# A change to a kernel

A Trainium2 kernel in Tile for eight cores. Each change is traced through the code before it is run; then its result is given, and at the end why.

## The inputs

The reference program's inputs, by name, type and shape, before any split over the cores:

~~~text
x: bfloat16 [64, 256, 256]
adj: bfloat16 [64, 256, 256]
L0_gnn_w_se: bfloat16 [3, 256]
L0_gnn_b_se: bfloat16 [3]
L0_gnn_conv1_w: bfloat16 [256, 256, 1]
L0_gnn_bn1_g: bfloat16 [256]
L0_gnn_bn1_b: bfloat16 [256]
L0_gnn_bn1_m: bfloat16 [256]
L0_gnn_bn1_v: bfloat16 [256]
L0_gnn_conv2_w: bfloat16 [256, 256, 17]
L0_gnn_bn2_g: bfloat16 [256]
L0_gnn_bn2_b: bfloat16 [256]
L0_gnn_bn2_m: bfloat16 [256]
L0_gnn_bn2_v: bfloat16 [256]
L0_gnn_w_msg: bfloat16 [256, 256]
L0_gnn_b_msg: bfloat16 [256]
L0_gnn_w_ih: bfloat16 [768, 512]
L0_gnn_b_ih: bfloat16 [768]
L0_gnn_w_hh: bfloat16 [768, 256]
L0_gnn_b_hh: bfloat16 [768]
L1_gnn_W_rel: bfloat16 [256, 256]
L1_gnn_b_rel: bfloat16 [256]
L1_gnn_W_root: bfloat16 [256, 256]
L1_gnn_ln_gamma: bfloat16 [256]
L1_gnn_ln_beta: bfloat16 [256]
~~~

## The kernel

This version passes the check below.

~~~python
from concourse import mybir, bass
from concourse.libnrt import PhysicalAddress, get_dma_mask_from_physical, logical_to_physical_core_id
from concourse.masks import make_identity
FP = mybir.dt.float32
BF = mybir.dt.bfloat16
I32 = mybir.dt.int32
ACT = mybir.ActivationFunctionType
OP = mybir.AluOpType
NB = 8
G = 4
EPS = 1e-5
def input_shard_spec():
    ax = ("core_a", "core_b", "hbm")
    return {"x": (ax, None, None), "adj": (ax, None, None)}
def kernel(tc, ins, outs):
    nc = tc.nc
    out = outs[0]
    groups = [list(range(8))]
    from contextlib import ExitStack
    es = ExitStack()
    with es:
        cst = es.enter_context(tc.sbuf_pool(name="cst", bufs=1))
        wk = es.enter_context(tc.sbuf_pool(name="wk", bufs=2))
        ps = es.enter_context(tc.psum_pool(name="ps", bufs=4))
        tmp_es = ExitStack()
        tmp = tmp_es.enter_context(tc.sbuf_pool(name="tmp", bufs=1))
        def mmt(shape, dt=FP):
            return ps.tile(shape, dt, name="mm", tag="mm", bufs=8)
        def cvt(shape):
            return mmt(shape)
        ident = cst.tile([128, 128], BF, name="ident")
        make_identity(nc, ident[:])
        xn = cst.tile([128, NB, 2, 256], BF, name="xn")
        an = tmp.tile([128, NB, 2, 256], BF, name="an")
        def load_nodes(eng, dst, src, b0, b1):
            eng.dma_start(out=dst[:, b0:b1].rearrange("q b t d -> q b (t d)"),
                          in_=src[b0:b1].rearrange("b (q t) d -> q b (t d)", t=2))
        def load_rows(eng, w, nt, cols, name):
            t = tmp.tile([128, nt, cols], BF, name=name)
            eng.dma_start(out=t[:], in_=w.rearrange("(t p) c -> p t c", p=128))
            return t
        prow = [cst.tile([16, 128], BF, name=f"prow{i}") for i in range(2)]
        pre = ["L0_gnn_"] * 10 + ["L1_gnn_"] * 2
        names = ["bn1_g", "bn1_b", "bn1_m", "bn1_v", "bn2_g", "bn2_b", "bn2_m", "bn2_v",
                 "b_ih", "b_hh", "ln_gamma", "ln_beta"]
        def load_params(eng, which, i):
            r = 0
            for n in which:
                src = ins[pre[n] + names[n]]
                k = src.shape[0] // 128
                eng.dma_start(out=prow[i][r:r + k, :], in_=src.rearrange("(k p) -> k p", p=128))
                r += k
        c2n = tmp.tile([128, 2, 256 * 17], BF, name="c2n")
        sen = cst.tile([3, 256], BF, name="sen")
        bse = cst.tile([128, 3], BF, name="bse")
        bmsg = cst.tile([128, 256], BF, name="bmsg")
        brel = cst.tile([128, 256], BF, name="brel")
        nc.vector.memset(bmsg[:], 0.0)
        nc.vector.memset(brel[:], 0.0)
        E = mybir.EngineType
        with tc.manual_schedule(engines={E.SP, E.Activation}):
            load_nodes(nc.sync, xn, ins["x"], 0, 2)
            load_params(nc.scalar, range(8), 0)
            c1n = load_rows(nc.sync, ins["L0_gnn_conv1_w"].rearrange("o i k -> o (i k)"), 2, 256, "c1n")
            load_nodes(nc.sync, xn, ins["x"], 2, 4)
            msn = load_rows(nc.sync, ins["L0_gnn_w_msg"], 2, 256, "msn")
            load_nodes(nc.sync, an, ins["adj"], 0, 4)
            c2src = ins["L0_gnn_conv2_w"].rearrange("(t p) i k -> t p (i k)", p=128)
            nc.sync.dma_start(out=c2n[:, 0, :], in_=c2src[0])
            nc.sync.dma_start(out=c2n[:, 1, :], in_=c2src[1])
            nc.gpsimd.dma_start(out=sen[:], in_=ins["L0_gnn_w_se"][:, :])
            nc.gpsimd.dma_start(out=bmsg[0:1, :], in_=ins["L0_gnn_b_msg"].rearrange("(o d) -> o d", o=1))
            nc.gpsimd.dma_start(out=bse[:], in_=ins["L0_gnn_b_se"][:].partition_broadcast(128))
            load_nodes(nc.sync, xn, ins["x"], 4, 8)
            load_nodes(nc.sync, an, ins["adj"], 4, 8)
            ihn = load_rows(nc.sync, ins["L0_gnn_w_ih"], 6, 512, "ihn")
            hhn = load_rows(nc.sync, ins["L0_gnn_w_hh"], 6, 256, "hhn")
            reln = load_rows(nc.sync, ins["L1_gnn_W_rel"], 2, 256, "reln")
            rootn = load_rows(nc.sync, ins["L1_gnn_W_root"], 2, 256, "rootn")
            load_params(nc.gpsimd, range(8, 12), 1)
            nc.gpsimd.dma_start(out=brel[0:1, :], in_=ins["L1_gnn_b_rel"].rearrange("(o d) -> o d", o=1))
        one_row = cst.tile([128, 128], BF, name="one_row")
        nc.vector.memset(one_row[:], 0.0)
        nc.vector.memset(one_row[0:1, :], 1.0)
        nident = cst.tile([128, 128], BF, name="nident")
        nc.vector.tensor_scalar_mul(nident[:], ident[:], -1.0)
        ones_c = cst.tile([128, 1], BF, name="ones_c")
        nc.vector.memset(ones_c[:], 1.0)
        def rsqrt(out_, v, n):
            t = wk.tile([128, n], FP, name="nt", tag=f"nt{n}", bufs=2)
            nc.vector.tensor_scalar(out_.bitcast(I32), v.bitcast(I32), -0.5, 1597463007.0, OP.mult, OP.add)
            for _ in range(3):
                nc.vector.tensor_mul(t[:], out_, out_)
                nc.vector.scalar_tensor_tensor(t[:], t[:], -0.5, v, OP.mult, OP.mult)
                nc.vector.scalar_tensor_tensor(out_, t[:], 1.5, out_, OP.add, OP.mult)
        pc = cst.tile([128, 32], FP, name="pc")
        bns = cst.tile([128, 8], FP, name="bns")
        gb = cst.tile([128, 8], FP, name="gb")
        def params_bn():
            pp = mmt([128, 16], BF)
            nc.tensor.transpose(pp[:], prow[0][:], ident[0:16, 0:16])
            nc.vector.tensor_copy(pc[:, 0:16], pp[:])
            tmp4 = cst.tile([128, 4], FP, name="tmp4")
            for k in range(2):
                nc.vector.tensor_scalar_add(tmp4[:, 2 * k:2 * k + 2], pc[:, 8 * k + 6:8 * k + 8], EPS)
            rs4 = cst.tile([128, 4], FP, name="rs4")
            rsqrt(rs4[:], tmp4[:], 4)
            for k in range(2):
                nc.vector.tensor_mul(bns[:, 2 * k:2 * k + 2], rs4[:, 2 * k:2 * k + 2], pc[:, 8 * k:8 * k + 2])
                nc.vector.tensor_mul(tmp4[:, 2 * k:2 * k + 2], bns[:, 2 * k:2 * k + 2], pc[:, 8 * k + 4:8 * k + 6])
                nc.vector.tensor_sub(bns[:, 4 + 2 * k:6 + 2 * k], pc[:, 8 * k + 2:8 * k + 4], tmp4[:, 2 * k:2 * k + 2])
        def params_rest():
            pp = mmt([128, 16], BF)
            nc.tensor.transpose(pp[:], prow[1][:], ident[0:16, 0:16])
            nc.vector.tensor_copy(pc[:, 16:32], pp[:])
            nc.vector.tensor_add(gb[:, 0:4], pc[:, 16:20], pc[:, 22:26])
            nc.vector.tensor_scalar_mul(gb[:, 0:4], gb[:, 0:4], 0.5)
            nc.vector.tensor_scalar_mul(gb[:, 4:6], pc[:, 26:28], 0.5)
            nc.vector.tensor_copy(gb[:, 6:8], pc[:, 20:22])
        evac_n = [0]
        def evac(dst, src, eng=None):
            evac_n[0] += 1
            if eng is nc.vector or (eng is None and evac_n[0] % 2):
                nc.vector.tensor_copy(dst, src)
            else:
                nc.scalar.copy(dst, src)
        xT = cst.tile([128, 2, NB, 256], BF, name="xT")
        aT = cst.tile([128, 2, NB, 256], BF, name="aT")
        def transpose_nodes(dst, src, b, strided):
            p = mmt([128, 2, 2, 2, 128], BF)
            for bb in range(2):
                for t in range(2):
                    for k in range(2):
                        if strided:
                            s = src[:, b + bb, t, k:256:2]
                        else:
                            s = src[:, b + bb, t, k * 128:(k + 1) * 128]
                        nc.tensor.transpose(p[:, k, bb, t, :], s, ident[:])
            evac(dst[:, :, b:b + 2, :], p[:].rearrange("p k b t n -> p k b (t n)"), nc.vector)
        def transpose_w(dst, src, nt, nk):
            per = max(1, 8 // nt)
            for k0 in range(0, nk, per):
                kn = min(per, nk - k0)
                p = mmt([128, per, nt, 128], BF)
                for k in range(kn):
                    for t in range(nt):
                        nc.tensor.transpose(p[:, k, t, :], src[:, t, (k0 + k) * 128:(k0 + k + 1) * 128], ident[:])
                evac(dst[:, k0:k0 + kn, :], p[:, 0:kn].rearrange("p k t n -> p k (t n)"))
                yield
        c1T = cst.tile([128, 2, 256], BF, name="c1T")
        msT = cst.tile([128, 2, 256], BF, name="msT")
        seT = cst.tile([128, 2, 3], BF, name="seT")
        flt = wk.tile([128, 37, 2, 256], BF, name="flt", tag="flt", bufs=1)
        w2 = flt[:, 0:17]
        f12, f21, f23, f32_, f22 = [flt[:, 17 + 4 * j:21 + 4 * j] for j in range(5)]
        w16 = w2[:, 16]
        def taps(k):
            return w2[:, k:k + 13:4]
        def direct(k, n):
            return [w2[:, k + 4 * j] for j in range(n)]
        def comb(f, five):
            return [f[:, j] for j in range(4)] + ([w16] if five else [])
        filt = {(1, 1): direct(0, 5), (1, 2): comb(f12, True), (1, 3): direct(2, 4),
                (2, 1): comb(f21, True), (2, 2): comb(f22, True), (2, 3): comb(f23, False),
                (3, 1): direct(1, 4), (3, 2): comb(f32_, False), (3, 3): direct(3, 4)}
        def prep_conv2():
            c2v = c2n[:].rearrange("p t (i k) -> p t i k", k=17)
            for ot in range(2):
                nc.vector.tensor_scalar(c2n[:, ot, :], c2n[:, ot, :], bns[:, 2 + ot:3 + ot], None, OP.mult)
                for k0 in (0, 2, 1, 3, 16):
                    nk = 4 if k0 < 4 else 1
                    p = mmt([128, 4, 2, 128], BF)
                    for j in range(nk):
                        for it in range(2):
                            nc.tensor.transpose(p[:, j, it, :], c2v[:, ot, it * 128:(it + 1) * 128, k0 + 4 * j], ident[:])
                    evac((taps(k0) if nk == 4 else w2[:, 16:17])[:, :, :, ot * 128:(ot + 1) * 128], p[:, 0:nk])
                    if ot == 1 and k0 == 2:
                        nc.vector.tensor_add(f12[:], taps(0), taps(2))
                    yield
            nc.gpsimd.tensor_add(f32_[:], taps(1), taps(3))
            nc.vector.tensor_add(f21[:], taps(0), taps(1))
            nc.vector.tensor_add(f23[:], taps(2), taps(3))
            nc.vector.tensor_add(f22[:], f21[:], f23[:])
        ihT = cst.tile([128, 4, 768], BF, name="ihT")
        hhT = cst.tile([128, 2, 768], BF, name="hhT")
        relw = cst.tile([128, 2, 256], BF, name="relw")
        rootw = cst.tile([128, 2, 256], BF, name="rootw")
        crow = cst.tile([128, 4, 256], BF, name="crow")
        def prep_rest():
            params_rest()
            yield
            yield from transpose_w(hhT, hhn, 6, 2)
            yield from transpose_w(ihT, ihn, 6, 4)
            for k in range(2):
                nc.vector.tensor_scalar(relw[:, k, :], reln[:, k, :], pc[:, 28 + k:29 + k], None, OP.mult)
                nc.vector.tensor_scalar(rootw[:, k, :], rootn[:, k, :], pc[:, 28 + k:29 + k], None, OP.mult)
            bsel = tmp.tile([128, 2, 2, 128], BF, name="bsel")
            nc.gpsimd.memset(bsel[:], 0.0)
            osel = tmp.tile([128, 128], BF, name="osel")
            nc.gpsimd.memset(osel[:], 0.0)
            nc.gpsimd.memset(crow[:], 0.0)
            for q in range(4):
                for k in range(2):
                    nc.gpsimd.tensor_copy(bsel[:, 0, k, 32 * q + 13:32 * q + 14], pc[:, 30 + k:31 + k])
                    nc.gpsimd.tensor_copy(bsel[:, 1, k, 32 * q + 14:32 * q + 15], pc[:, 30 + k:31 + k])
                nc.gpsimd.memset(osel[0:1, 32 * q + 14:32 * q + 15], 1.0)
            yield
            pcr = mmt([128, 256])
            for k in range(2):
                nc.tensor.matmul(pcr[:], bsel[:, 0, k, :], reln[:, k, :], start=(k == 0), stop=False)
                nc.tensor.matmul(pcr[:], bsel[:, 1, k, :], rootn[:, k, :], start=False, stop=False)
            nc.tensor.matmul(pcr[:], osel[:], brel[:], start=False, stop=True)
            for q in range(4):
                nc.vector.tensor_copy(crow[32 * q:32 * q + 32, q, :], pcr[32 * q:32 * q + 32, :])
            yield
        xcv = cst.tile([128, 2, NB, 256], BF, name="xcv")
        xnm = cst.tile([128, 2, NB, 256], BF, name="xnm")
        hp = [cst.tile([128, 2, G, 4, 68], BF, name=f"hp{g}") for g in range(NB // G)]
        lrTs = {}
        sqs = {}
        def conv1(g, first=False):
            b0 = g * G
            h = hp[g]
            nc.gpsimd.memset(h[:, :, :, :, 0:2], 0.0)
            nc.gpsimd.memset(h[:, :, :, :, 66:68], 0.0)
            for b in range(b0, b0 + G, 2):
                transpose_nodes(xT, xn, b, False)
                yield
            if first:
                yield from transpose_w(c1T, c1n, 2, 2)
                params_bn()
                yield from transpose_w(msT, msn, 2, 2)
                psp = mmt([128, 2, 4], BF)
                for k in range(2):
                    nc.tensor.transpose(psp[:, k, 0:3], sen[:, k * 128:(k + 1) * 128], ident[0:3, 0:3])
                nc.vector.tensor_copy(seT[:], psp[:, :, 0:3])
                yield
            for b in range(b0, b0 + G, 2):
                for ot in range(2):
                    p = mmt([128, 512])
                    for k in range(2):
                        nc.tensor.matmul(p[:], c1T[:, k, ot * 128:(ot + 1) * 128], xT[:, k, b:b + 2, :],
                                         start=(k == 0), stop=(k == 1))
                    nc.scalar.activation(h[:, ot, b - b0:b - b0 + 2, :, 2:66].rearrange("p b (t e) m -> p (b t) e m", e=2),
                                         p[:].rearrange("p (x m e) -> p x e m", e=2, m=64), ACT.Relu,
                                         bias=bns[:, 4 + ot:5 + ot], scale=bns[:, ot:ot + 1])
                yield
        def seqs(g, u):
            h = hp[g]
            sq = sqs.setdefault(g, {})
            P = [h[:, :, :, c, :].rearrange("p i b m -> p (i b) m") for c in (0, 2, 1, 3)]
            ve, po = nc.vector, nc.gpsimd
            def seq(name, a, bb, la, lb, n, eng, tag=None):
                s = wk.tile([128, 2, G, 68], BF, name="s" + name, tag="s" + (tag or name), bufs=1)
                v = s[:].rearrange("p i b m -> p (i b) m")
                eng.tensor_sub(v[:, :, 0:n], a[:, :, la:la + n], bb[:, :, lb:lb + n])
                sq[name] = s
                return v
            if u == 1:
                d = seq("d01", P[0], P[1], 0, 0, 68, ve, "d")
                v2 = seq("12", P[2], P[3], 0, 0, 68, ve)
                seq("11", d, v2, 0, 0, 68, ve)
                seq("13", d, v2, 1, 0, 67, po)
            elif u == 3:
                d = seq("d12", P[1], P[2], 0, 0, 68, po, "d")
                v2 = seq("32", P[3], P[0], 0, 1, 67, ve)
                seq("31", d, v2, 0, 0, 67, ve)
                seq("33", d, v2, 1, 0, 67, po)
            else:
                sq["22"] = h[:, :, :, 3, :]
                seq("21", P[1], P[3], 0, 0, 68, po)
                seq("23", P[1], P[3], 1, 0, 67, po)
        def message(g):
            b0 = g * G
            ve, po = nc.vector, nc.gpsimd
            lr = wk.tile([128, 2, 2, G, 32], BF, name="lr", tag="lr", bufs=2)
            nc.gpsimd.memset(lr[:], 0.0)
            sp = mmt([128, 2, G, 4])
            for t in range(2):
                for b in range(G):
                    for k in range(2):
                        nc.tensor.matmul(sp[:, t, b, 0:3], xT[:, k, b0 + b, t * 128:(t + 1) * 128], seT[:, k, :],
                                         start=(k == 0), stop=(k == 1))
            s32 = wk.tile([128, 2 * G, 4], FP, name="sml", tag="sml", bufs=2)
            spv = sp[:].rearrange("p t b c -> p (t b) c")
            nc.vector.tensor_tensor(s32[:, :, 0:3], spv[:, :, 0:3],
                                    bse[:].unsqueeze(1).to_broadcast([128, 2 * G, 3]), OP.add)
            yield
            L = lr[:, 0].rearrange("p t b c -> p (t b) c")
            R = lr[:, 1].rearrange("p t b c -> p (t b) c")
            po.tensor_copy(R[:, :, 0:3], s32[:, :, 0:3])
            po.tensor_copy(R[:, :, 6:9], s32[:, :, 0:3])
            po.tensor_sub(R[:, :, 3:6], s32[:, :, 0:3], R[:, :, 0:3])
            po.tensor_scalar_mul(L[:, :, 0:3], R[:, :, 0:3], -2.0)
            po.tensor_scalar_mul(L[:, :, 3:6], R[:, :, 0:3], -2.0)
            po.tensor_scalar_mul(L[:, :, 6:9], R[:, :, 3:6], -2.0)
            ss = wk.tile([128, 2 * G, 4], FP, name="ss", tag="ss", bufs=2)
            ve.tensor_mul(ss[:, :, 0:3], s32[:, :, 0:3], s32[:, :, 0:3])
            ve.tensor_reduce(ss[:, :, 3:4], ss[:, :, 0:3], mybir.AxisListType.X, OP.add)
            ve.tensor_copy(L[:, :, 9:10], ss[:, :, 3:4])
            ve.tensor_sub(L[:, :, 10:11], ss[:, :, 3:4], L[:, :, 9:10])
            ve.tensor_copy(R[:, :, 11:13], L[:, :, 9:11])
            po.memset(L[:, :, 11:13], 1.0)
            po.memset(L[:, :, 14:15], 1.0)
            po.memset(R[:, :, 9:11], 1.0)
            for b in range(b0, b0 + G, 2):
                transpose_nodes(aT, an, b, True)
                yield
            sp2 = mmt([128, 2, G, 1])
            for t in range(2):
                for b in range(G):
                    for k in range(2):
                        nc.tensor.matmul(sp2[:, t, b, :], aT[:, k, b0 + b, t * 128:(t + 1) * 128], ones_c[:],
                                         start=(k == 0), stop=(k == 1))
            nc.vector.tensor_copy(L[:, :, 13:14], sp2[:].rearrange("p t b c -> p (t b) c"))
            def msgs(b):
                msg = wk.tile([128, 2, 256], BF, name="msg", tag="msg", bufs=2)
                p = mmt([128, 2, 256])
                for t in range(2):
                    for k in range(2):
                        nc.tensor.matmul(p[:, t, :], xT[:, k, b0 + b, t * 128:(t + 1) * 128], msT[:, k, :],
                                         start=(k == 0), stop=False)
                    nc.tensor.matmul(p[:, t, :], one_row[:], bmsg[:], start=False, stop=True)
                nc.scalar.activation(msg[:], p[:], ACT.Relu)
                return msg
            def nmp(b, msg, am):
                p = mmt([128, 2, 256])
                for dt in range(2):
                    for t in range(2):
                        nc.tensor.matmul(p[:, dt, :], msg[:, t, dt * 128:(dt + 1) * 128], am[:, t, :],
                                         start=(t == 0), stop=(t == 1))
                nc.scalar.copy(xnm[:, :, b0 + b, :], p[:])
            nxt = msgs(0)
            yield
            lrp = mmt([128, 2, 2, 128], BF)
            for s in range(2):
                for t in range(2):
                    nc.tensor.transpose(lrp[:, s, t, :], lr[:, s, t].rearrange("p b c -> p (b c)"), ident[:])
            lrT = wk.tile([128, 2, 256], BF, name="lrT", tag="lrT", bufs=2)
            nc.vector.tensor_copy(lrT[:], lrp[:].rearrange("p s t n -> p s (t n)"))
            lrTs[g] = lrT
            prev = None
            for b in range(G):
                msg = nxt
                yield
                p = mmt([128, 2, 256])
                for t in range(2):
                    nc.tensor.matmul(p[:, t, :], lrT[32 * b:32 * b + 13, 0, t * 128:(t + 1) * 128],
                                     lrT[32 * b:32 * b + 13, 1, :], start=True, stop=True,
                                     tile_position=(32 * b, 0))
                am = wk.tile([128, 2, 256], BF, name="am", tag="am", bufs=2)
                nc.scalar.activation(am[:], p[:], ACT.Exp, scale=-1.0)
                nc.vector.tensor_mul(am[:], am[:], aT[:, :, b0 + b, :])
                if b + 1 < G:
                    yield
                    if prev is not None:
                        nmp(*prev)
                        prev = None
                    nxt = msgs(b + 1)
                    prev = (b, msg, am)
                else:
                    yield
                    if prev is not None:
                        nmp(*prev)
                    yield
                    nmp(b, msg, am)
            yield
        def conv2(g, after=None):
            b0 = g * G
            sq = sqs[g]
            M = {}
            for u in (1, 3, 2):
                for ot in range(2):
                    cx, cy = cvt([128, 2, G, 64]), cvt([128, G, 64])
                    for v, dst in ((1, cx[:, 0]), (3, cx[:, 1]), (2, cy[:])):
                        f = filt[(u, v)]
                        s = sq[f"{u}{v}"]
                        inj = {(1, 1): (ident, 0, 0), (1, 3): (ident, 0, 1),
                               (3, 1): (nident, 1, 0), (3, 3): (nident, 1, 1)}.get((u, v))
                        n = 2 * len(f) + (inj is not None)
                        if inj is not None:
                            w_, t_, e_ = inj
                            nc.tensor.matmul(dst, w_[:], xT[:, ot, b0:b0 + G, t_ * 128 + e_:t_ * 128 + 128:2],
                                             start=True, stop=False)
                        i = int(inj is not None)
                        for it in range(2):
                            for j, wt in enumerate(f):
                                nc.tensor.matmul(dst, wt[:, it, ot * 128:(ot + 1) * 128], s[:, it, :, j:j + 64],
                                                 start=(i == 0), stop=(i == n - 1))
                                i += 1
                        if v != 2:
                            yield
                    tq = wk.tile([128, G * 64], FP, name="tq", tag="tq", bufs=2)
                    if u == 2:
                        nc.scalar.activation(tq[:], cy[:].rearrange("p b m -> p (b m)"), ACT.Identity,
                                             bias=bns[:, 6 + ot:7 + ot])
                    else:
                        nc.scalar.copy(tq[:], cy[:].rearrange("p b m -> p (b m)"))
                    m = wk.tile([128, 2, G * 64], BF, name=f"m{u}", tag=f"m{u}", bufs=2 if u != 2 else 1)
                    nc.vector.tensor_tensor(m[:], cx[:].rearrange("p e b m -> p e (b m)"),
                                            tq[:].unsqueeze(1).to_broadcast([128, 2, G * 64]), OP.add)
                    M[u, ot] = m
                    if u == 2:
                        for par, uu, op in ((0, 1, OP.add), (1, 3, OP.subtract)):
                            y = M[uu, ot]
                            nc.vector.tensor_tensor(y[:].rearrange("p e x -> p (e x)"),
                                                    m[:].rearrange("p e x -> p (e x)"),
                                                    y[:].rearrange("p e x -> p (e x)"), op)
                            nc.scalar.activation(
                                xcv[:, ot, b0:b0 + G, par * 128:par * 128 + 128].rearrange("p b (m e) -> p e b m", e=2),
                                y[:].rearrange("p e (b m) -> p e b m", b=G), ACT.Relu)
                    yield
                if after is not None:
                    after(u)
        held = {}
        def stage_f(b):
            srcs_i = [xcv[:, 0, b:b + 2, :], xcv[:, 1, b:b + 2, :], xnm[:, 0, b:b + 2, :], xnm[:, 1, b:b + 2, :]]
            srcs_h = [xT[:, 0, b:b + 2, :], xT[:, 1, b:b + 2, :]]
            q = wk.tile([128, 2, 512], BF, name="q", tag="q", bufs=2)
            def gate(col, ih, hh, extra=None):
                p = mmt([128, 512])
                lst = []
                if hh:
                    lst += [(hhT[:, k, col:col + 128], srcs_h[k]) for k in range(2)]
                if ih:
                    lst += [(ihT[:, k, col:col + 128], srcs_i[k]) for k in (2, 3, 0, 1)]
                if extra is not None:
                    lst.append((ident[:], extra))
                for i, (w, s) in enumerate(lst):
                    nc.tensor.matmul(p[:], w, s, start=(i == 0), stop=(i == len(lst) - 1))
                return p
            def wt(name):
                return wk.tile([128, 512], BF, name=name, tag=name, bufs=2)
            for dt in range(2):
                c0 = dt * 128
                pr = gate(c0, True, True)
                tr = wt("tr")
                nc.scalar.activation(tr[:], pr[:], ACT.Tanh, bias=gb[:, dt:dt + 1], scale=0.5)
                yield
                phn = gate(512 + c0, False, True)
                ghn = wt("ghn")
                nc.scalar.activation(ghn[:], phn[:], ACT.Identity, bias=gb[:, 4 + dt:5 + dt], scale=0.5)
                rg = wt("rg")
                nc.vector.scalar_tensor_tensor(rg[:], tr[:], 1.0, ghn[:], OP.add, OP.mult)
                pz = gate(256 + c0, True, True)
                tz = wt("tz")
                nc.scalar.activation(tz[:], pz[:], ACT.Tanh, bias=gb[:, 2 + dt:3 + dt], scale=0.5)
                yield
                pn = gate(512 + c0, True, False, rg[:])
                nn = wt("nn")
                nc.scalar.activation(nn[:], pn[:], ACT.Tanh, bias=gb[:, 6 + dt:7 + dt])
                dd = wt("dd")
                xf = xT[:, dt, b:b + 2, :].rearrange("p b n -> p (b n)")
                nc.vector.tensor_sub(dd[:], xf, nn[:])
                nc.vector.scalar_tensor_tensor(q[:, dt, :], tz[:], -1.0, dd[:], OP.add, OP.mult)
                yield
            st = wk.tile([128, 4, 6], FP, name="st", tag="st", bufs=2)
            mv = wk.tile([128, 4, 2], FP, name="mv", tag="mv", bufs=2)
            va = wk.tile([128, 2, 4], FP, name="va", tag="va", bufs=2)
            rsd = wk.tile([128, 2, 4], FP, name="rsd", tag="rsd", bufs=2)
            nmr = wk.tile([128, 4], FP, name="nmr", tag="nmr", bufs=2)
            y = wk.tile([128, 2, 2, 256], BF, name="y", tag="y", bufs=2)
            x1n = wk.tile([128, 2, 2, 256], BF, name="x1n", tag="x1n", bufs=2)
            hn = wk.tile([128, 2, 2, 256], BF, name="hn", tag="hn", bufs=2)
            p = mmt([128, 2, 2, 2, 128], BF)
            for bb in range(2):
                for t in range(2):
                    for dt in range(2):
                        o = bb * 256 + t * 128
                        nc.tensor.transpose(p[:, bb, t, dt, :], q[:, dt, o:o + 128], ident[:])
            for bb in range(2):
                nc.vector.scalar_tensor_tensor(y[:, bb].rearrange("p t d -> p (t d)"),
                                               xn[:, b + bb].rearrange("p t d -> p (t d)"), 4.0,
                                               p[:, bb].rearrange("p t d n -> p (t d n)"), OP.mult, OP.add)
                for t in range(2):
                    i = bb * 2 + t
                    nc.vector.bn_stats(st[:, i, :], y[:, bb, t, :])
                    nc.vector.bn_aggr(mv[:, i, :], st[:, i, :])
            nc.vector.tensor_scalar(va[:, 0, :], mv[:, :, 1], 0.25, EPS, OP.mult, OP.add)
            nc.vector.tensor_scalar(va[:, 1, :], mv[:, :, 1], 1.0 + EPS, 4 * EPS * EPS, OP.mult, OP.add)
            rsqrt(rsd[:].rearrange("p a b -> p (a b)"), va[:].rearrange("p a b -> p (a b)"), 8)
            nc.vector.scalar_tensor_tensor(nmr[:], mv[:, :, 0], -1.0, rsd[:, 0, :], OP.mult, OP.mult)
            for bb in range(2):
                for t in range(2):
                    i = bb * 2 + t
                    nc.vector.tensor_scalar(hn[:, bb, t, :], y[:, bb, t, :],
                                            mv[:, i, 0:1], rsd[:, 1, i:i + 1], OP.subtract, OP.mult)
                    nc.scalar.activation(x1n[:, bb, t, :], y[:, bb, t, :], ACT.Identity,
                                         bias=nmr[:, i:i + 1], scale=rsd[:, 0, i:i + 1])
            yield
            held[b] = (x1n, hn)
        def stage_k(b, last=False):
            lrT, bl = lrTs[b // G], b % G
            x1n, hn = held.pop(b)
            mine = wk.tile([128, 2, 512], BF, name="mine", tag="mine", bufs=2)
            hT = wk.tile([128, 2, 2, 256], BF, name="hT", tag="hT", bufs=2)
            ag = [None, None]
            w = x1n
            st2 = wk.tile([128, 4, 6], FP, name="st2", tag="st2", bufs=2)
            mv2 = wk.tile([128, 4, 2], FP, name="mv2", tag="mv2", bufs=2)
            rs2 = wk.tile([128, 4], FP, name="rs2", tag="rs2", bufs=2)
            va2 = wk.tile([128, 4], FP, name="va2", tag="va2", bufs=2)
            p = mmt([128, 2, 2, 2, 128], BF)
            for bb in range(2):
                for t in range(2):
                    for k in range(2):
                        nc.tensor.transpose(p[:, k, bb, t, :], hn[:, bb, t, k * 128:(k + 1) * 128], ident[:])
            evac(hT[:], p[:].rearrange("p k b t n -> p k b (t n)"), nc.vector)
            for bb in range(2):
                pa = mmt([128, 2, 256])
                for dt in range(2):
                    for t in range(2):
                        nc.tensor.matmul(pa[:, dt, :], hn[:, bb, t, dt * 128:(dt + 1) * 128], aT[:, t, b + bb, :],
                                         start=(t == 0), stop=(t == 1))
                ag[bb] = wk.tile([128, 2, 256], BF, name="ag", tag="ag", bufs=2)
                nc.scalar.copy(ag[bb][:], pa[:])
            yield
            def finish(lo, n):
                nc.vector.tensor_scalar_add(va2[:, lo:lo + n], mv2[:, lo:lo + n, 1], EPS)
                rsqrt(rs2[:, lo:lo + n], va2[:, lo:lo + n], n)
                for i in range(lo, lo + n):
                    bb, t = i // 2, i % 2
                    nc.vector.tensor_scalar(mine[:, bb, t * 256:(t + 1) * 256], w[:, bb, t, :],
                                            mv2[:, i, 0:1], rs2[:, i:i + 1], OP.subtract, OP.mult)
            for bb in range(2):
                pcv = mmt([128, 2, 256])
                for t in range(2):
                    for k in range(2):
                        nc.tensor.matmul(pcv[:, t, :], hT[:, k, bb, t * 128:(t + 1) * 128], rootw[:, k, :],
                                         start=(k == 0), stop=False)
                    nc.tensor.matmul(pcv[:, t, :], lrT[:, 0, t * 128:(t + 1) * 128], crow[:, bl + bb, :],
                                     start=False, stop=False)
                    for k in range(2):
                        nc.tensor.matmul(pcv[:, t, :], ag[bb][:, k, t * 128:(t + 1) * 128], relw[:, k, :],
                                         start=False, stop=(k == 1))
                nc.vector.scalar_tensor_tensor(w[:, bb], pcv[:], 0.0, x1n[:, bb], OP.max, OP.add)
                for t in range(2):
                    i = bb * 2 + t
                    nc.vector.bn_stats(st2[:, i, :], w[:, bb, t, :])
                    nc.vector.bn_aggr(mv2[:, i, :], st2[:, i, :])
                if last:
                    finish(2 * bb, 2)
                    send(b + bb, 1, mine[:, bb:bb + 1, :])
                    yield
            if not last:
                finish(0, 4)
                send(b, 2, mine[:])
            yield
        x_es = [None]
        slots = {}
        def open_exchange(recv, sends):
            if x_es[0] is not None:
                x_es[0].close()
            x_es[0] = ExitStack()
            aps, o = [], 0
            for b, n in sends:
                aps.append(recv[:, o * 4096:(o + n) * 4096].rearrange("p (r b f) -> p r b f", r=8, b=n))
                o += n
            cc = x_es[0].enter_context(tc.collective(replica_groups=groups, shared_outs=aps, sems=len(sends),
                                                 alternate_barrier_sems=True))
            for (b, n), ap, sem in zip(sends, aps, cc.sems):
                slots[b] = (cc, ap, sem)
        def send(b, n, src):
            cc, ap, sem = slots[b]
            ov = out.rearrange("(r b) (q t) d -> b q r (t d)", b=NB, t=2)
            for arm in tc.SwitchCoreId([E.Pool, E.SP], n=128):
                rank = arm.logical % 8
                home = arm.logical - rank
                to = logical_to_physical_core_id(home)
                if rank:
                    cc.remote_dma(ap[:, rank], src, remote_sem=sem, pid=PhysicalAddress.from_phys(to).pnc,
                                  routing_id=arm.pa.rid, dma_engine_mask=get_dma_mask_from_physical(int(arm), to))
                else:
                    for bb in range(n):
                        nc.sync.dma_start(out=ov[b + bb][:, 0, :], in_=src[:, bb, :])
                    cc.wait_entry_barrier(synchronizes=[ap])
                    total = sum(bin(get_dma_mask_from_physical(logical_to_physical_core_id(home + r), to)).count("1")
                                for r in range(1, 8))
                    cc.wait_inc(sem, total, acquire=[ap])
                    for bb in range(n):
                        nc.sync.dma_start(out=ov[b + bb][:, 1:8, :], in_=ap[:, 1:8, bb, :])
        def step(g_, n=1):
            for _ in range(n):
                try:
                    next(g_)
                except StopIteration:
                    return False
            return True
        def weave(*gs):
            gs = list(gs)
            while gs:
                gs = [g_ for g_ in gs if step(g_)]
        def chain(*gs):
            for g_ in gs:
                yield from g_
        def pause(n):
            for _ in range(n):
                yield
        def all_seqs(g):
            for u in (1, 3, 2):
                seqs(g, u)
            yield
        with tc.manual_schedule(engines={mybir.EngineType.PE}):
            weave(chain(conv1(0, True), all_seqs(0)))
            weave(message(0), prep_conv2())
            weave(conv2(0, lambda u: seqs(1, u)), chain(conv1(1), prep_rest(), message(1)))
            tmp_es.close()
            late = es.enter_context(tc.sbuf_pool(name="late", bufs=1, reuse_waits="tile"))
            recv_a = late.tile([128, 4 * 4096], BF, name="recv_a")
            open_exchange(recv_a, ((0, 2), (2, 2)))
            weave(conv2(1), chain(stage_f(0), pause(5), stage_k(0), stage_f(2)))
            weave(chain(stage_f(4), stage_k(2)))
            recv_b = wk.tile([128, 4 * 4096], BF, name="recv_b", tag="flt", bufs=1)
            open_exchange(recv_b, ((4, 2), (6, 1), (7, 1)))
            weave(chain(stage_f(6), stage_k(4), stage_k(6, True)))
            x_es[0].close()
~~~

## The check

Each version is built for the chip and then run in the instruction-level simulator with its race detector on. The run must end, and the outputs must be finite and agree with the reference within bounds. A version can fail by a data race, a semaphore race, a deadlock, NaN or inf, wrong values, a read of memory that it has not written, or a refusal by the build. The simulator fills memory that was never written with NaN and refuses most reads of bytes that still belong to an earlier tile. Tile gives a tile its slot at its first write; tiles of one tag take their slots in the order in which the code first writes them, while other ready work may be reordered; a deadlock over slots is found when the kernel is built.

## Change 1, to the kernel above

~~~diff
--- before.py
+++ after.py
@@ -39,7 +39,7 @@
             t = tmp.tile([128, nt, cols], BF, name=name)
             eng.dma_start(out=t[:], in_=w.rearrange("(t p) c -> p t c", p=128))
             return t
-        prow = [cst.tile([16, 128], BF, name=f"prow{i}") for i in range(2)]
+        prow = [cst.tile([16, 128], BF, name=f"prow{i}") for i in range(3)]
         pre = ["L0_gnn_"] * 10 + ["L1_gnn_"] * 2
         names = ["bn1_g", "bn1_b", "bn1_m", "bn1_v", "bn2_g", "bn2_b", "bn2_m", "bn2_v",
                  "b_ih", "b_hh", "ln_gamma", "ln_beta"]
@@ -60,7 +60,8 @@
         E = mybir.EngineType
         with tc.manual_schedule(engines={E.SP, E.Activation}):
             load_nodes(nc.sync, xn, ins["x"], 0, 2)
-            load_params(nc.scalar, range(8), 0)
+            load_params(nc.scalar, range(4), 0)
+            load_params(nc.gpsimd, range(4, 8), 2)
             c1n = load_rows(nc.sync, ins["L0_gnn_conv1_w"].rearrange("o i k -> o (i k)"), 2, 256, "c1n")
             load_nodes(nc.sync, xn, ins["x"], 2, 4)
             msn = load_rows(nc.sync, ins["L0_gnn_w_msg"], 2, 256, "msn")
@@ -82,33 +83,31 @@
         one_row = cst.tile([128, 128], BF, name="one_row")
         nc.vector.memset(one_row[:], 0.0)
         nc.vector.memset(one_row[0:1, :], 1.0)
-        nident = cst.tile([128, 128], BF, name="nident")
-        nc.vector.tensor_scalar_mul(nident[:], ident[:], -1.0)
         ones_c = cst.tile([128, 1], BF, name="ones_c")
         nc.vector.memset(ones_c[:], 1.0)
         def rsqrt(out_, v, n):
             t = wk.tile([128, n], FP, name="nt", tag=f"nt{n}", bufs=2)
-            nc.vector.tensor_scalar(out_.bitcast(I32), v.bitcast(I32), -0.5, 1597463007.0, OP.mult, OP.add)
-            for _ in range(3):
+            c = 0.703952253
+            nc.vector.tensor_scalar(out_.bitcast(I32), v.bitcast(I32), -0.5, 1595932665.0, OP.mult, OP.add)
+            for k0, k1 in ((-1.0, 2.38924456), (-0.5 * c ** 3, 1.5 * c)):
                 nc.vector.tensor_mul(t[:], out_, out_)
-                nc.vector.scalar_tensor_tensor(t[:], t[:], -0.5, v, OP.mult, OP.mult)
-                nc.vector.scalar_tensor_tensor(out_, t[:], 1.5, out_, OP.add, OP.mult)
+                nc.vector.scalar_tensor_tensor(t[:], t[:], k0, v, OP.mult, OP.mult)
+                nc.vector.scalar_tensor_tensor(out_, t[:], k1, out_, OP.add, OP.mult)
         pc = cst.tile([128, 32], FP, name="pc")
         bns = cst.tile([128, 8], FP, name="bns")
         gb = cst.tile([128, 8], FP, name="gb")
-        def params_bn():
-            pp = mmt([128, 16], BF)
-            nc.tensor.transpose(pp[:], prow[0][:], ident[0:16, 0:16])
-            nc.vector.tensor_copy(pc[:, 0:16], pp[:])
-            tmp4 = cst.tile([128, 4], FP, name="tmp4")
-            for k in range(2):
-                nc.vector.tensor_scalar_add(tmp4[:, 2 * k:2 * k + 2], pc[:, 8 * k + 6:8 * k + 8], EPS)
-            rs4 = cst.tile([128, 4], FP, name="rs4")
-            rsqrt(rs4[:], tmp4[:], 4)
-            for k in range(2):
-                nc.vector.tensor_mul(bns[:, 2 * k:2 * k + 2], rs4[:, 2 * k:2 * k + 2], pc[:, 8 * k:8 * k + 2])
-                nc.vector.tensor_mul(tmp4[:, 2 * k:2 * k + 2], bns[:, 2 * k:2 * k + 2], pc[:, 8 * k + 4:8 * k + 6])
-                nc.vector.tensor_sub(bns[:, 4 + 2 * k:6 + 2 * k], pc[:, 8 * k + 2:8 * k + 4], tmp4[:, 2 * k:2 * k + 2])
+        def params_bn(k):
+            pp = mmt([128, 8], BF)
+            nc.tensor.transpose(pp[:], prow[2 * k][0:8, :], ident[0:8, 0:8])
+            c = pc[:, 8 * k:8 * k + 8]
+            nc.vector.tensor_copy(c, pp[:])
+            v = cst.tile([128, 2], FP, name=f"bnv{k}")
+            nc.vector.tensor_scalar_add(v[:], c[:, 6:8], EPS)
+            rs = cst.tile([128, 2], FP, name=f"bnr{k}")
+            rsqrt(rs[:], v[:], 2)
+            nc.vector.tensor_mul(bns[:, 2 * k:2 * k + 2], rs[:], c[:, 0:2])
+            nc.vector.tensor_mul(v[:], bns[:, 2 * k:2 * k + 2], c[:, 4:6])
+            nc.vector.tensor_sub(bns[:, 4 + 2 * k:6 + 2 * k], c[:, 2:4], v[:])
         def params_rest():
             pp = mmt([128, 16], BF)
             nc.tensor.transpose(pp[:], prow[1][:], ident[0:16, 0:16])
@@ -166,7 +165,6 @@
         def prep_conv2():
             c2v = c2n[:].rearrange("p t (i k) -> p t i k", k=17)
             for ot in range(2):
-                nc.vector.tensor_scalar(c2n[:, ot, :], c2n[:, ot, :], bns[:, 2 + ot:3 + ot], None, OP.mult)
                 for k0 in (0, 2, 1, 3, 16):
                     nk = 4 if k0 < 4 else 1
                     p = mmt([128, 4, 2, 128], BF)
@@ -228,7 +226,7 @@
                 yield
             if first:
                 yield from transpose_w(c1T, c1n, 2, 2)
-                params_bn()
+                params_bn(0)
                 yield from transpose_w(msT, msn, 2, 2)
                 psp = mmt([128, 2, 4], BF)
                 for k in range(2):
@@ -262,7 +260,7 @@
                 seq("11", d, v2, 0, 0, 68, ve)
                 seq("13", d, v2, 1, 0, 67, po)
             elif u == 3:
-                d = seq("d12", P[1], P[2], 0, 0, 68, po, "d")
+                d = seq("d12", P[1], P[2], 0, 0, 68, ve, "d")
                 v2 = seq("32", P[3], P[0], 0, 1, 67, ve)
                 seq("31", d, v2, 0, 0, 67, ve)
                 seq("33", d, v2, 1, 0, 67, po)
@@ -365,7 +363,7 @@
                     yield
                     nmp(b, msg, am)
             yield
-        def conv2(g, after=None):
+        def conv2(g, after=None, last=False):
             b0 = g * G
             sq = sqs[g]
             M = {}
@@ -375,14 +373,7 @@
                     for v, dst in ((1, cx[:, 0]), (3, cx[:, 1]), (2, cy[:])):
                         f = filt[(u, v)]
                         s = sq[f"{u}{v}"]
-                        inj = {(1, 1): (ident, 0, 0), (1, 3): (ident, 0, 1),
-                               (3, 1): (nident, 1, 0), (3, 3): (nident, 1, 1)}.get((u, v))
-                        n = 2 * len(f) + (inj is not None)
-                        if inj is not None:
-                            w_, t_, e_ = inj
-                            nc.tensor.matmul(dst, w_[:], xT[:, ot, b0:b0 + G, t_ * 128 + e_:t_ * 128 + 128:2],
-                                             start=True, stop=False)
-                        i = int(inj is not None)
+                        n, i = 2 * len(f), 0
                         for it in range(2):
                             for j, wt in enumerate(f):
                                 nc.tensor.matmul(dst, wt[:, it, ot * 128:(ot + 1) * 128], s[:, it, :, j:j + 64],
@@ -391,14 +382,11 @@
                         if v != 2:
                             yield
                     tq = wk.tile([128, G * 64], FP, name="tq", tag="tq", bufs=2)
-                    if u == 2:
-                        nc.scalar.activation(tq[:], cy[:].rearrange("p b m -> p (b m)"), ACT.Identity,
-                                             bias=bns[:, 6 + ot:7 + ot])
-                    else:
-                        nc.scalar.copy(tq[:], cy[:].rearrange("p b m -> p (b m)"))
+                    nc.scalar.activation(tq[:], cy[:].rearrange("p b m -> p (b m)"), ACT.Identity,
+                                         bias=bns[:, 6 + ot:7 + ot] if u == 2 else 0.0, scale=bns[:, 2 + ot:3 + ot])
                     m = wk.tile([128, 2, G * 64], BF, name=f"m{u}", tag=f"m{u}", bufs=2 if u != 2 else 1)
-                    nc.vector.tensor_tensor(m[:], cx[:].rearrange("p e b m -> p e (b m)"),
-                                            tq[:].unsqueeze(1).to_broadcast([128, 2, G * 64]), OP.add)
+                    nc.vector.scalar_tensor_tensor(m[:], cx[:].rearrange("p e b m -> p e (b m)"), bns[:, 2 + ot:3 + ot],
+                                                   tq[:].unsqueeze(1).to_broadcast([128, 2, G * 64]), OP.mult, OP.add)
                     M[u, ot] = m
                     if u == 2:
                         for par, uu, op in ((0, 1, OP.add), (1, 3, OP.subtract)):
@@ -406,14 +394,18 @@
                             nc.vector.tensor_tensor(y[:].rearrange("p e x -> p (e x)"),
                                                     m[:].rearrange("p e x -> p (e x)"),
                                                     y[:].rearrange("p e x -> p (e x)"), op)
+                            yv = y[:].rearrange("p e (b m) -> p e b m", b=G)
+                            (nc.vector if last else nc.gpsimd).tensor_add(
+                                yv, yv, xT[:, ot, b0:b0 + G, par * 128:par * 128 + 128].rearrange(
+                                    "p b (m e) -> p e b m", e=2))
                             nc.scalar.activation(
                                 xcv[:, ot, b0:b0 + G, par * 128:par * 128 + 128].rearrange("p b (m e) -> p e b m", e=2),
-                                y[:].rearrange("p e (b m) -> p e b m", b=G), ACT.Relu)
+                                yv, ACT.Relu)
                     yield
                 if after is not None:
                     after(u)
         held = {}
-        def stage_f(b):
+        def stage_f(b, split=False):
             srcs_i = [xcv[:, 0, b:b + 2, :], xcv[:, 1, b:b + 2, :], xnm[:, 0, b:b + 2, :], xnm[:, 1, b:b + 2, :]]
             srcs_h = [xT[:, 0, b:b + 2, :], xT[:, 1, b:b + 2, :]]
             q = wk.tile([128, 2, 512], BF, name="q", tag="q", bufs=2)
@@ -433,15 +425,15 @@
                 return wk.tile([128, 512], BF, name=name, tag=name, bufs=2)
             for dt in range(2):
                 c0 = dt * 128
+                phn = gate(512 + c0, False, True)
+                ghn = wt("ghn")
+                nc.scalar.activation(ghn[:], phn[:], ACT.Identity, bias=gb[:, 4 + dt:5 + dt], scale=0.5)
                 pr = gate(c0, True, True)
                 tr = wt("tr")
                 nc.scalar.activation(tr[:], pr[:], ACT.Tanh, bias=gb[:, dt:dt + 1], scale=0.5)
-                yield
-                phn = gate(512 + c0, False, True)
-                ghn = wt("ghn")
-                nc.scalar.activation(ghn[:], phn[:], ACT.Identity, bias=gb[:, 4 + dt:5 + dt], scale=0.5)
                 rg = wt("rg")
                 nc.vector.scalar_tensor_tensor(rg[:], tr[:], 1.0, ghn[:], OP.add, OP.mult)
+                yield
                 pz = gate(256 + c0, True, True)
                 tz = wt("tz")
                 nc.scalar.activation(tz[:], pz[:], ACT.Tanh, bias=gb[:, 2 + dt:3 + dt], scale=0.5)
@@ -456,8 +448,6 @@
                 yield
             st = wk.tile([128, 4, 6], FP, name="st", tag="st", bufs=2)
             mv = wk.tile([128, 4, 2], FP, name="mv", tag="mv", bufs=2)
-            va = wk.tile([128, 2, 4], FP, name="va", tag="va", bufs=2)
-            rsd = wk.tile([128, 2, 4], FP, name="rsd", tag="rsd", bufs=2)
             nmr = wk.tile([128, 4], FP, name="nmr", tag="nmr", bufs=2)
             y = wk.tile([128, 2, 2, 256], BF, name="y", tag="y", bufs=2)
             x1n = wk.tile([128, 2, 2, 256], BF, name="x1n", tag="x1n", bufs=2)
@@ -476,17 +466,21 @@
                     i = bb * 2 + t
                     nc.vector.bn_stats(st[:, i, :], y[:, bb, t, :])
                     nc.vector.bn_aggr(mv[:, i, :], st[:, i, :])
-            nc.vector.tensor_scalar(va[:, 0, :], mv[:, :, 1], 0.25, EPS, OP.mult, OP.add)
-            nc.vector.tensor_scalar(va[:, 1, :], mv[:, :, 1], 1.0 + EPS, 4 * EPS * EPS, OP.mult, OP.add)
-            rsqrt(rsd[:].rearrange("p a b -> p (a b)"), va[:].rearrange("p a b -> p (a b)"), 8)
-            nc.vector.scalar_tensor_tensor(nmr[:], mv[:, :, 0], -1.0, rsd[:, 0, :], OP.mult, OP.mult)
-            for bb in range(2):
-                for t in range(2):
-                    i = bb * 2 + t
-                    nc.vector.tensor_scalar(hn[:, bb, t, :], y[:, bb, t, :],
-                                            mv[:, i, 0:1], rsd[:, 1, i:i + 1], OP.subtract, OP.mult)
-                    nc.scalar.activation(x1n[:, bb, t, :], y[:, bb, t, :], ACT.Identity,
-                                         bias=nmr[:, i:i + 1], scale=rsd[:, 0, i:i + 1])
+                if not split and bb == 0:
+                    continue
+                lo, hi = (2 * bb, 2 * bb + 2) if split else (0, 4)
+                va = wk.tile([128, 2, hi - lo], FP, name="va", tag=f"va{hi - lo}", bufs=2)
+                rsd = wk.tile([128, 2, hi - lo], FP, name="rsd", tag=f"rsd{hi - lo}", bufs=2)
+                nc.vector.tensor_scalar(va[:, 0, :], mv[:, lo:hi, 1], 0.25, EPS, OP.mult, OP.add)
+                nc.vector.tensor_scalar(va[:, 1, :], mv[:, lo:hi, 1], 1.0 + EPS, 4 * EPS * EPS, OP.mult, OP.add)
+                rsqrt(rsd[:].rearrange("p a b -> p (a b)"), va[:].rearrange("p a b -> p (a b)"), 2 * (hi - lo))
+                for i in range(lo, hi):
+                    nc.vector.tensor_scalar(hn[:, i // 2, i % 2, :], y[:, i // 2, i % 2, :],
+                                            mv[:, i, 0:1], rsd[:, 1, i - lo:i - lo + 1], OP.subtract, OP.mult)
+                nc.vector.scalar_tensor_tensor(nmr[:, lo:hi], mv[:, lo:hi, 0], -1.0, rsd[:, 0, :], OP.mult, OP.mult)
+                for i in range(lo, hi):
+                    nc.scalar.activation(x1n[:, i // 2, i % 2, :], y[:, i // 2, i % 2, :], ACT.Identity,
+                                         bias=nmr[:, i:i + 1], scale=rsd[:, 0, i - lo:i - lo + 1])
             yield
             held[b] = (x1n, hn)
         def stage_k(b, last=False):
@@ -500,13 +494,12 @@
             mv2 = wk.tile([128, 4, 2], FP, name="mv2", tag="mv2", bufs=2)
             rs2 = wk.tile([128, 4], FP, name="rs2", tag="rs2", bufs=2)
             va2 = wk.tile([128, 4], FP, name="va2", tag="va2", bufs=2)
-            p = mmt([128, 2, 2, 2, 128], BF)
             for bb in range(2):
-                for t in range(2):
-                    for k in range(2):
-                        nc.tensor.transpose(p[:, k, bb, t, :], hn[:, bb, t, k * 128:(k + 1) * 128], ident[:])
-            evac(hT[:], p[:].rearrange("p k b t n -> p k b (t n)"), nc.vector)
-            for bb in range(2):
+                p = mmt([128, 2, 2, 128], BF)
+                for t in range(2):
+                    for k in range(2):
+                        nc.tensor.transpose(p[:, k, t, :], hn[:, bb, t, k * 128:(k + 1) * 128], ident[:])
+                evac(hT[:, :, bb, :], p[:].rearrange("p k t n -> p k (t n)"), nc.vector)
                 pa = mmt([128, 2, 256])
                 for dt in range(2):
                     for t in range(2):
@@ -514,7 +507,7 @@
                                          start=(t == 0), stop=(t == 1))
                 ag[bb] = wk.tile([128, 2, 256], BF, name="ag", tag="ag", bufs=2)
                 nc.scalar.copy(ag[bb][:], pa[:])
-            yield
+                yield
             def finish(lo, n):
                 nc.vector.tensor_scalar_add(va2[:, lo:lo + n], mv2[:, lo:lo + n, 1], EPS)
                 rsqrt(rs2[:, lo:lo + n], va2[:, lo:lo + n], n)
@@ -541,10 +534,13 @@
                 if last:
                     finish(2 * bb, 2)
                     send(b + bb, 1, mine[:, bb:bb + 1, :])
+                    if bb == 0:
+                        yield
+                elif bb == 0:
                     yield
-            if not last:
-                finish(0, 4)
-                send(b, 2, mine[:])
+                else:
+                    finish(0, 4)
+                    send(b, 2, mine[:])
             yield
         x_es = [None]
         slots = {}
@@ -593,6 +589,14 @@
         def chain(*gs):
             for g_ in gs:
                 yield from g_
+        def take(g_, n):
+            for _ in range(n):
+                if not step(g_):
+                    return
+                yield
+        def play(*parts):
+            for g_, n in parts:
+                step(g_, n)
         def pause(n):
             for _ in range(n):
                 yield
@@ -601,16 +605,26 @@
                 seqs(g, u)
             yield
         with tc.manual_schedule(engines={mybir.EngineType.PE}):
-            weave(chain(conv1(0, True), all_seqs(0)))
-            weave(message(0), prep_conv2())
-            weave(conv2(0, lambda u: seqs(1, u)), chain(conv1(1), prep_rest(), message(1)))
+            weave(conv1(0, True))
+            m0 = message(0)
+            step(m0, 4)
+            seqs(0, 1)
+            prep = prep_conv2()
+            weave(prep, chain(pause(2), take(m0, 4)))
+            params_bn(1)
+            seqs(0, 3)
+            seqs(0, 2)
+            weave(conv2(0, lambda u: seqs(1, u)), chain(conv1(1), m0, prep_rest(), message(1)))
             tmp_es.close()
             late = es.enter_context(tc.sbuf_pool(name="late", bufs=1, reuse_waits="tile"))
             recv_a = late.tile([128, 4 * 4096], BF, name="recv_a")
             open_exchange(recv_a, ((0, 2), (2, 2)))
-            weave(conv2(1), chain(stage_f(0), pause(5), stage_k(0), stage_f(2)))
-            weave(chain(stage_f(4), stage_k(2)))
+            f = {b: stage_f(b, b == 6) for b in range(0, NB, 2)}
+            k = {b: stage_k(b, b == 6) for b in range(0, NB, 2)}
+            c = conv2(1, last=True)
+            weave(c, chain(f[0], pause(4), k[0], take(f[2], 4)))
+            play((f[2], 2), (f[4], 1), (f[2], 2), (f[4], 5), (k[2], 2), (f[4], 2), (k[2], 3))
             recv_b = wk.tile([128, 4 * 4096], BF, name="recv_b", tag="flt", bufs=1)
             open_exchange(recv_b, ((4, 2), (6, 1), (7, 1)))
-            weave(chain(stage_f(6), stage_k(4), stage_k(6, True)))
+            play((f[6], 6), (k[4], 2), (f[6], 2), (k[4], 3), (k[6], 5))
             x_es[0].close()
~~~

### Trace

1. Hunks, in order.
- `prow` gains a third [16,128] tile. bn2 parameters load into `prow[2]` by gpsimd, and bn1 stays in `prow[0]`.
- `nident` goes; `rsqrt` gets new constants and two rounds.
- `params_bn(k)` uses `pc` columns 8k..8k+7 and new tiles `bnv{k}`, `bnr{k}`.
- `prep_conv2` no longer scales `c2n`; `d12` moves to VectorE.
- `conv2` drops the injected matmuls, scales at evacuation and adds `xT` on GpSimd or VectorE.
- `stage_f` reorders its gates and may split LayerNorm, with tags `va{n}`, `rsd{n}`. `stage_k` transposes per `bb` and yields differently.
- `take` and `play` appear, and the driver is rewritten with exact step counts.

2. Parameters. `range(4)` gives four vectors of 2 rows each, so rows 0..7 of `prow[0]`. `range(4, 8)` starts again at `r = 0` and fills rows 0..7 of `prow[2]`. `prow[2 * k][0:8, :]` reads exactly those for k = 0 and 1. Columns of `c` are gamma 0:2, beta 2:4, mean 4:6, variance 6:8, as the arithmetic uses them. `bns` gets 0:2 and 4:6 for k=0, 2:4 and 6:8 for k=1. Rows 8..15 are unwritten; does anything read them? `ident[0:8, 0:8]` and the 8-row slice say no.

3. `rsqrt`. Round 1 gives y1 = y(2.38924456 − v·y²), which is the estimate without its factor c. Newton on c·y1 is y1(1.5c − 0.5c³·v·y1²), which is exactly the second pair. A first-round error near 7e-4 falls below 1e-6. The integer seed, computed in fp32 near 1.6e9, rounds by about 64, which is negligible. Values hold.

4. When is `bns` ready? `params_bn(0)` comes before conv1's activations. `params_bn(1)` follows `weave(prep, ...)`, and the old reader of `bns[:, 2 + ot]` in `prep_conv2` is removed. The first new reader is in `conv2(0)`, later in the code. Closed.

5. `conv2` algebra. tq = s·cy + bias (bias only for u=2), and m = s·cx + tq, so both halves carry the scale. Even rows are m2 + M1, odd rows m2 − M3. Formerly x entered M1 with `ident` and M3 with minus identity, so x was added in both halves. Now `xT[..., par*128 : par*128+128]`, with `(m e)` split to e,b,m, is added to `yv` before Relu. e=0 is v=1, as before. Dropping the injection makes `n, i = 2 * len(f), 0`: for (1,1), n=10, start at i=0, stop at i=9. (3,3) has 4 taps, n=8. Each group starts exactly once.

6. Operand legality. `scalar_tensor_tensor` reads one PSUM tensor (`cx`), `tq` from SBUF and a [128,1] scalar; the Trainium skill's PSUM page permits one PSUM tensor input on VectorE. The GpSimd add touches `y` and `xT`, both SBUF. Its `xT` pattern has three free dims (e step 1, b step 256, m step 2); the skill gives tensor_tensor three 3-D patterns, so it fits. The new activation has immediate bias 0.0 and a pointer scale; each may be an immediate or pointer.

7. Does `cx` share a bank with its neighbours when two groups open in it? v=1 and v=3 write disjoint columns of one 2 KiB bank, and the v=1 group finishes before v=3 starts. A clear by the second cannot damage a finished sum, since only bits are cleared.

8. `message(0)` by steps. Steps 1–4 end after `nxt = msgs(0)`. `take(m0, 4)` runs 5–8: lrT, am(0), msgs(1), am(1). Steps 9–14 run inside the chain with `conv2(0)`, ending with `nmp(3)`. `xnm` for batches 0..3 is complete before `stage_f(0)`. At the pause after step 8, two msg tiles and two am tiles are live; step 9 consumes (0) through `nmp` before writing msgs(2). Two slots suffice.

9. Does `seqs(1, 1)` read `hp[1]` too early? `conv2(0)` yields 6 times per u, so `after(1)` runs in its 7th step. `conv1(1)` writes its last `h` in its 4th step of the chain. The weave gives it 6 steps by then. `seqs(0, 1)` follows the whole of `weave(conv1(0, True))`, and (0,3), (0,2) precede `conv2(0)`. Tag `sd` has one slot: d01 is released by its readers for s11 and s13 before d12, all earlier in the code.

10. `tmp_es.close()`: the users of `an`, `c2n`, `ihn` and `reln` are in `m0`, `prep`, `prep_rest` and `message(1)`, all drained by the weaves before it.

11. `stage_f` has 6 yields in the dt loop, a 7th after LayerNorm, and `held[b]` is set on step 8. f[2]: 4+2+2=8 before k[2]. f[4]: 1+5+2=8 before k[4]. f[6]: 6+2=8 before k[6]. `stage_k` non-last sends in step 4; k[2] and k[4] get 2+3=5. k[6] sends 6 in step 3 and 7 in step 4 of 5. `send(2, ...)` thus comes before the first exchange closes, and sends keep the order 0,2,4,6,7. `c` is drained before f[4] starts, so `xcv` 4..7 is written and `flt` is free before `recv_b`.

12. Slots. `x1n` and `hn` have two each. When f[4] reaches step 7, only f[2]'s pair is live; when f[6] does, only f[4]'s. `q`: f[4] writes its first half after f[2]'s step 8. `ag` and `hT` are written by one `stage_k` at a time.

13. A tag meets another: split `stage_f` uses `tag=f"va{hi - lo}"`, that is `va2`, which `stage_k` already owns. Is there a cycle? Both are 16 bytes with bufs 2. First writes run k0, k2, f6 first half, f6 second half, k4, k6. k4 calls tile() in its first step but writes only in `finish`, after f[6]'s step 7. Every release depends on earlier instructions, so sharing only adds waits.

14. Split LayerNorm. For bb=0, lo..hi=0..2; `rsd[:, 1, i - lo]` stays inside [2,2]. For bb=1, 2..4. Unsplit, bb=0 continues and bb=1 covers 0..4 after both `y` halves. All of `hn`, `x1n` and `nmr` are written.

15. Space, bytes per partition. cst 68,084; wk 103,344 (flt 37,888; nine s tiles 9,792; gate tiles 12,288; y, x1n, hn 12,288); tmp 40,192. Sum 211,620 against about 208 KiB. Rounding small tiles to 32 bytes gives about 212,000. `prow2` replaces `nident` byte for byte; the growth is under 200 bytes. `late` needs 32,768, below tmp's 40,192. It fits, with about 1 KB spare.

16. PSUM. Only `cx` is held across yields; every other mm tile is evacuated by instructions whose inputs come earlier in PE order. `stage_k`'s p shrinks to 1 KiB. Eight slots cannot form a cycle.

17. Weighing: no fault was found. The riskiest new access is the residual read of `xT` added in place to `y`, closed by the e,b,m rearrangement in step 5; next is the shared `va2` tag, closed by its write order in step 13, and the thin space margin. The forecast is a pass.

Verdict before the run: it passes the check (chance of passing: 86 in 100).

### Result

The version passed the check.

## Why change 1 passed

A near version read memory that it had not written, or went out of bounds:

~~~text
concourse.bass_interp.WorkerFailure: Worker process crashed during simulation: 1 (exit code 1), 2 (exit code 1), 3 (exit code 1), 4 (exit code 1), 5 (exit code 1), 6 (exit code 1), 7 (exit code 1), 8 (exit code 1)
Worker 1 raised RuntimeError: Attempt to read data for sbuf tensor hp1_183 (id: 42) accessed memory that's uninitialized
(The other workers' errors are in this exception's `raised`, and on stderr.)
~~~

From that version to this one:

~~~diff
--- before.py
+++ after.py
@@ -186,5 +186,4 @@
         crow = cst.tile([128, 4, 256], BF, name="crow")
         def prep_rest():
-            params_bn(1)
             params_rest()
             yield
@@ -613,7 +612,8 @@
             prep = prep_conv2()
             weave(prep, chain(pause(2), take(m0, 4)))
+            params_bn(1)
             seqs(0, 3)
             seqs(0, 2)
-            weave(conv2(0, lambda u: seqs(1, u)), chain(m0, conv1(1), prep_rest(), message(1)))
+            weave(conv2(0, lambda u: seqs(1, u)), chain(conv1(1), m0, prep_rest(), message(1)))
             tmp_es.close()
             late = es.enter_context(tc.sbuf_pool(name="late", bufs=1, reuse_waits="tile"))
~~~

The place most easily broken is the driver's weave, where `seqs(1, 1)` must find `hp[1]` already written. `conv2` yields three times per `ot`, so six times per `u`; `after(1)` therefore runs in its 7th step, and `weave` steps `conv2(0)` first in each round. With `chain(conv1(1), m0, ...)`, `conv1(1)` writes its last `h` in round 4, three rounds ahead.

The near version has `chain(m0, conv1(1), ...)`. `m0` had run 8 of its 14 yields, so it fills rounds 1 to 6. `conv1(1)` starts in round 7, behind `seqs(1, 1)`. The reads of `hp1` then precede their writer in code order, so no dependency makes them wait. The message names `hp1`; the reader is likely the subtraction for `d01`.

The same diff moves `params_bn(1)`. Inside `prep_rest` it would come in round 11, while `conv2(0)` reads `bns[:, 2 + ot:3 + ot]` in its 3rd step. That is a second read before write, which the message does not show. The passing version has neither.

The deciding rule comes from the code and the Tile model: a read depends only on writes traced before it, and the simulator refuses most reads of unwritten bytes, as the message shows for `hp1`.

The trace in hindsight. The forecast was right. Step 9 decided it: the 7th step of `conv2(0)` against the 4th of `conv1(1)` recounts correctly, and the near run fails where that order is reversed. Step 4 closes the other half, `bns`.

The space sum (68,084 + 103,344 + 40,192 = 211,620 bytes), the `stage_f` and `stage_k` step counts and the shared `va2` order all recount.

Step 16's "Eight slots cannot form a cycle" was asserted from PE order rather than traced slot by slot, and step 3's error of 7e-4 was stated without derivation. Step 15's rounded total was an estimate. The result settles that it builds without a slot deadlock, fits, and stays within the bounds; it settles nothing about the chip, which is not run.

To carry over. When generators are woven and their order in a chain changes, count the yields to each callback and confirm that the writer's step comes earlier in code than the callback's read. Do the same for a parameter computation moved between them.
